# A change to a kernel

A Trainium2 kernel in raw Bass. Each change is traced through the code before it is run; then its result is given, and at the end why.

## The inputs

From the reference program:

~~~python
kernel_name = 'mk_gnn_preln_d2_gnn_r32_e39a25'
~~~

The reference program's inputs, by name, type and shape:

~~~text
x: float32 [3125, 128]
src: int32 [103125]
dst: int32 [103125]
edge_attr_64: float32 [103125, 64]
L0_gnn_W1: float32 [128, 256]
L0_gnn_a_src1: float32 [256]
L0_gnn_a_dst1: float32 [256]
L0_gnn_b1: float32 [256]
L0_gnn_W2: float32 [256, 128]
L0_gnn_a_src2: float32 [128]
L0_gnn_a_dst2: float32 [128]
L0_gnn_b2: float32 [128]
L1_gnn_W: float32 [128, 128]
L1_gnn_att_src: float32 [128]
L1_gnn_att_dst: float32 [128]
L1_gnn_bias: float32 [128]
L1_gnn_We: float32 [64, 128]
L1_gnn_be: float32 [128]
~~~

## The kernel

This version passes the check below. Parts that the changes do not touch are left out, as marked.

~~~python
from contextlib import ExitStack
import concourse.bass as bass
from concourse import mybir
def gat_stack_kernel(nc, x, edges, W1, a_src1, a_dst1, b1, W2, a_src2, a_dst2, b2,
                     W3, a_src3, a_dst3, b3, out):
    fp32, bf16 = mybir.dt.float32, mybir.dt.bfloat16
    i32, u8 = mybir.dt.int32, mybir.dt.uint8
    ALU, ACT, AX = mybir.AluOpType, mybir.ActivationFunctionType, mybir.AxisListType
    MAX_OVER_PARTITIONS = bass.bass_isa.ReduceOp.max
    N, D = x.shape
    E = edges.shape[0]
    H1 = W1.shape[1]
    KH = H1 // 128
    P = 125
    T = N // P
# ... lines 16 to 18 left out
    WG = NW // P
    TW = P // WQ
    SLOTS = 256
# ... lines 22 to 29 left out
    CT = 5
    NC = T // CT
    CD = CT * P
    CW = CD // WQ
    RING = 8
    LEAD = 5
    HW = D + 1
    AW = D + 2
    EX = EP + T
    U = 10
    EPS, SLOPE = 1e-5, 0.2
    SPAN_LIMIT = 100.0
    MAGIC = 12582912.0
    assert T * P == N and NW * WQ == N and WG * P == NW and EP * P == E and NS * SAMPLE == EP
    assert EX % U == 0 and WC == P
    WP = -(-P // PAIR) * PAIR
    SPLIT = (0, 26, 52, 78, 102, P)
    WMAX = 26
    COLS = 128
    OH = COLS * WMAX * KC
# ... lines 50 to 55 stand in the diff
            return ctx.enter_context(nc.sbuf_tensor(name, shape, dt))
        def sem(name):
            return ctx.enter_context(nc.semaphore(name))
        C = sb("C", [P, NW * WC], u8)
        C5 = C[:, :].rearrange("p (c t n) -> p c t n", c=NC, t=T)
        xr = sb("xr", [P, T, D])
        hA = sb("hA", [P, T, HW])
        hB = sb("hB", [128, T * HW])
        hB3 = hB[0:P, :].rearrange("p (t f) -> p t f", f=HW)
        iota_t = hB[:, 0:COLS * LANES // 2].bitcast(bf16).rearrange("p (c n) -> p c n", c=COLS)
        scratch = sb("scratch", [128, 2 * OH])
        edge_sb = sb("edge_sb", [P, EP, 2], i32)
        gathered = sb("gathered", [P, WG, SLOTS * 2], i32)
        gath4 = gathered[:, :, :].rearrange("p g (e c) -> p g e c", c=2)
        key_lo = sb("key_lo", [128, WG, WP, KC], bf16)
        key_col = sb("key_col", [128, WG, WP, KC], bf16)
        ident = sb("ident", [128, 128])
# ... lines 73 to 95 left out
        fast = sb("fast", [1, 1], i32)
# ... lines 97 to 118 left out
        b_rest = sb("b_rest", [P, T])
        shift = sb("shift", [P, 1])
        g_row = sb("g_row", [P, T])
        r_src = sb("r_src", [P, T])
        r_inv = sb("r_inv", [P, T])
        e_src = sb("e_src", [P, T])
        back_fast = sb("back_fast", [P, T])
        mu = sb("mu", [P, CT])
        e_top = sb("e_top", [P, CT])
        m_top = sb("m_top", [P, CT])
        uv = sb("uv", [P, 2, CT])
        back = sb("back", [P, CT])
        kappa = sb("kappa", [P, T])
        zk = sb("zk", [P, 3, CT])
# ... lines 133 to 138 stand in the diff
        NSL = WG * SLOTS
        def slot_plane(at):
            return scratch[0:P, at:at + NSL].rearrange("p (g e) -> p g e", g=WG)
        k_hi, k_lo, k_dl, k_ok = (slot_plane(OH + i * NSL) for i in range(4))
        k_in = slot_plane(0)
        hot_lo = [sc_b[:, 2 * i * OH:(2 * i + 1) * OH].rearrange("p (g c n) -> p g c n", c=COLS, n=LANES) for i in range(2)]
        hot_col = [sc_b[:, (2 * i + 1) * OH:(2 * i + 1) * OH + P * WMAX * KC].rearrange("p (g c n) -> p g c n", c=P, n=LANES)
                   for i in range(2)]
        g_lo, g_col, g_hi, g_dst, g_win, g_shift = (scratch[0:P, i * EX:(i + 1) * EX] for i in range(6))
        g_at = 6 * EX
        g_iota = scratch[0:P, g_at:g_at + WQ * WC]
        g_plane = scratch[0:P, g_at + 640:g_at + 640 + WQ * WC]
        g_hot = scratch[0:P, g_at + 1280:g_at + 1280 + U * 3 * P].bitcast(bf16).rearrange(
            "p (u k c) -> p u k c", u=U, k=6)
        ring = [scratch[0:P, i * CD:(i + 1) * CD] for i in range(RING + 1)]
        slot = [ring[s % RING if s < T - 1 else RING] for s in range(T)]
        side = scratch[0:P, (RING + 1) * CD:(RING + 2) * CD]
        at = (RING + 2) * CD
        top_a = scratch[0:P, at:at + CD]
        rest_sb = scratch[0:P, at + CD:at + 2 * CD]
        side_b = rest_sb
        at += 2 * CD
        raw = scratch[0:P, at:at + CT * HW].rearrange("p (t f) -> p t f", f=HW)
        at += CT * HW
        agg = scratch[0:P, at:at + CT * D].rearrange("p (t f) -> p t f", f=D)
        at += CT * D
        gn = scratch[0:P, at:at + CT * D].rearrange("p (t f) -> p t f", f=D)
        at += CT * D
        featT = scratch[0:D, at:at + CD]
        at += CD
        h1T = scratch[:, at:at + KH * CD].rearrange("p (k n) -> p k n", k=KH)
        at += KH * CD
        side_c = scratch[0:P, at:at + CD]
        at += CD
        wide = (side, side_c)
        assert at <= 2 * OH and g_at + 1280 + U * 3 * P <= 2 * OH and NS * NW <= 4 * OH
        ps = ctx.enter_context(nc.psum_tensor("ps", [128, 8 * 512], fp32))
        def tiles(at, n=CT, width=P, rows=P):
            return ps[0:rows, at:at + 128 * n].rearrange("p (t c) -> p t c", c=128)[:, :, 0:width]
        def acc_at(t):
            return 512 * (t // 3) + HW * (t % 3)
        ROWU, TOP1, TOP0, WORK, NEW = 1024, 1664, 2304, 3072, 3072
        ROWV = TOP1
        def work_at(i):
            return WORK + 128 * i
# ... lines 184 to 239 left out
        mode_ready = sem("mode_ready")
# ... lines 241 to 247 left out
        raw_used = sem("raw_used")
# ... lines 249 to 256 left out
        top_max = [sem(f"top_max{L}") for L in range(3)]
# ... lines 258 to 260 left out
        exps_ready = sem("exps_ready")
        rinv_ready = sem("rinv_ready")
        h_scaled = [sem(f"h_scaled{L}") for L in range(3)]
        prod_done = [sem(f"prod_done{L}") for L in range(3)]
        over_done = [sem(f"over_done{L}") for L in range(3)]
        rowmax_ok = [sem(f"rowmax_ok{L}") for L in range(3)]
        pool_done = [sem(f"pool_done{L}") for L in range(3)]
        uv_ready = [sem(f"uv_ready{L}") for L in range(3)]
        e_ready = [sem(f"e_ready{L}") for L in range(3)]
        mx_done = [sem(f"mx_done{L}") for L in range(3)]
        p_ready = [sem(f"p_ready{L}") for L in range(3)]
        rz_ready = sem("rz_ready")
        feat_T = sem("feat_T")
        feat_sb = sem("feat_sb")
        h1_ps = sem("h1_ps")
        h1_half = sem("h1_half")
# ... lines 277 to 282 stand in the diff
        res_lin = sem("res_lin")
        g_ready = sem("g_ready")
        y_ready = sem("y_ready")
        out_done = sem("out_done")
        rest_in = sem("rest_in")
        rest_e = sem("rest_e")
        rest_mx = sem("rest_mx")
        rest_p = sem("rest_p")
        rest_pe = sem("rest_pe")
        N_WEIGHTS, N_CONSTS = 15, 7
        EARLY = 3
        AHEAD = 5
        SUMS_AT = 0
# ... lines 296 to 302 stand in the diff
        STATS = (15, 16)
        POST_POOL = [((12, 0),), ((12, 2), (17, 3)), ((12, 0), (15, 1), (18, 2))]
        POST_PE = [(12, 15, 21), (18, None, 21), (None, None, None)]
        POST_ACT = [(16, 19, 24), (19, 22, 24), (None, None, None)]
        REST_PE, REST_ACT = 18, 21
        LAYERS = 3
        FEAT_AT = (4, 4, 4, 4, 3)
        h_of = [hA[:, :, :], hB3, hA[:, :, :]]
        new_of = [hB3, hA[:, :, :], None]
        def step_no(L, c, s):
            return (L * NC + c) * T + s
        def in_layer(c, s):
            return c * T + s
        POOL_S = (3, 5, 7, 9, 11, 14, 16, 18, 20, 22)
        NP = len(POOL_S)
# ... lines 318 to 324 left out
        def pool_no(c, s):
            return c * NP + pool_before(s)
        def prod_no(c, s):
            return c * (T - NP) + s - pool_before(s)
        block = ctx.enter_context(nc.Block())
        @block.sync
        def _(sp):
            sp.dma_start(edge_sb[:, :, :], edges.rearrange("(p k) c -> p k c", p=P)).then_inc(edges_in, 16)
            sp.dma_start(xr[:, :, :], x_v).then_inc(x_in, 16)
            sp.dma_start(w1[:, :], W1).then_inc(weights_in, 16)
            sp.dma_start(w2[:, :, 0:D], W2.rearrange("(k p) f -> p k f", p=128)).then_inc(weights_in, 16)
            sp.dma_start(w3[:, 0:D], W3).then_inc(weights_in, 16)
            for k in range(KH):
                sp.dma_start(b1c[:, k:k + 1], b1[128 * k:128 * (k + 1)].unsqueeze(1)).then_inc(weights_in, 16)
            for i, a in enumerate((a_src1, a_dst1)):
                for k in range(KH):
                    sp.dma_start(av1[:, k, i:i + 1], a[128 * k:128 * (k + 1)].unsqueeze(1)).then_inc(weights_in, 16)
            for v, pair in ((av2, (a_src2, a_dst2)), (av3, (a_src3, a_dst3))):
                for i, a in enumerate(pair):
                    sp.dma_start(v[:, i:i + 1], a.unsqueeze(1)).then_inc(weights_in, 16)
            sp.dma_start(b2r[:, :], b2.unsqueeze(0).broadcast_to([P, D])).then_inc(weights_in, 16)
            sp.dma_start(b3r[:, :], b3.unsqueeze(0).broadcast_to([P, D])).then_inc(weights_in, 16)
            sp.wait_ge(flag_ok, 1)
            with sp.If(sp.value_load(general[0:1, 0:1], min_val=0, max_val=1)):
                with sp.Fori(0, P) as b:
                    first = sp.snap(b * WQ * WQ)
                    sp.wait_ge(gen_plane, b + 1)
                    sp.dma_start(rest_d[:, :, bass.ds(first, WQ * WQ)],
                                 g_plane.rearrange("p (t d) -> p t d", t=T)).then_inc(gen_stored, 16)
            def rest_loads(L, c):
                with sp.If(sp.value_load(general[0:1, 0:1], min_val=0, max_val=1)):
                    sp.wait_ge(gen_stored, 16 * P + 1)
                    with sp.Fori(0, T) as s:
                        tile, first = sp.snap(s + 0), sp.snap(c * CD)
                        sp.wait_ge(rest_pe, step_no(L, c, s) + 1)
                        sp.wait_ge(counts_done, 1)
                        sp.dma_start(rest_sb, rest_d[:, bass.ds(tile, 1), bass.ds(first, CD)].rearrange(
                            "p t d -> p (t d)")).then_inc(rest_in, 16)
# ... lines 363 to 375 stand in the diff
        def _(pool):
            g = nc.gpsimd
            g.iota(win_dst, [[WQ, NW]], 0, channel_multiplier=0,
                   allow_small_or_imprecise_dtypes=True).then_inc(consts, 1)
            g.iota(win_base[:, :], [[WQ * P, WG]], 0, channel_multiplier=WQ,
                   allow_small_or_imprecise_dtypes=True).then_inc(consts, 1)
            g.iota(gath4[:, :, REAL:SLOTS, :], [[WQ * P, WG], [1, WQ], [0, 2]], 0,
                   channel_multiplier=WQ).then_inc(consts, 1)
            g.memset(ident[:, :], 1.0).then_inc(consts, 1)
            pool.wait_ge(consts, 4)
            g.affine_select(out=ident[:, :], in_=ident[:, :], compare_op=ALU.is_equal, fill=0.0, base=0,
                            pattern=[[-1, 128]], channel_multiplier=1).then_inc(consts, 1)
            g.memset(neghalf[:, :], -0.5).then_inc(consts, 1)
            g.iota(numbers[:, :], [[1, P]], 0, channel_multiplier=0,
# ... lines 390 to 394 left out
            for i in range(WG):
                g.indirect_dma_start(gathered[:, i, 0:2 * REAL], None, edges,
# ... lines 397 to 410 left out
            def blocks(L, c, s0, s1):
                for s in POOL_S:
                    if s0 <= s < s1:
                        n, A = pool_no(c, s), slot[s]
                        pool.wait_ge(rowmax_ok[L], n + 1)
                        g.tensor_tensor(A, A, wide[n % 2], ALU.mult).then_inc(pool_done[L], 1)
            def residual(c):
                pool.wait_ge(rz_ready, NC + c + 1)
                g.tensor_tensor(agg, raw[:, :, 0:D], rz[:, :].unsqueeze(2).broadcast_to([P, CT, D]),
                                ALU.mult).then_inc(raw_used, 1)
                pool.wait_ge(raw_used, NC + c + 2)
                xc = xr[:, c * CT:(c + 1) * CT, :]
                g.tensor_tensor(xc, xc, agg, ALU.add).then_inc(x_ready, 1)
            def scaled_sums(c):
                pool.wait_ge(rz_ready, c + 1)
                pool.wait_ge(feat_T, c)
                g.tensor_tensor(agg, raw[:, :, 0:D], rz[:, :].unsqueeze(2).broadcast_to([P, CT, D]),
                                ALU.mult).then_inc(raw_used, 1)
            def result(c, part):
                n = (LAYERS - 1) * NC + c
                xc = xr[:, c * CT:(c + 1) * CT, :]
                if part == 0:
                    pool.wait_ge(rz_ready, n + 1)
                    g.tensor_tensor(agg, raw[:, :, 0:D], rz[:, :].unsqueeze(2).broadcast_to([P, CT, D]),
                                    ALU.mult).then_inc(raw_used, 1)
                elif part == 1:
                    pool.wait_ge(raw_used, n + 2)
                    g.tensor_tensor(xc, xc, agg, ALU.add).then_inc(res_lin, 1)
                else:
                    pool.wait_ge(res_lin, c + 1)
                    g.tensor_tensor(xc, xc, b3r[:, :].unsqueeze(1).broadcast_to([P, CT, D]),
                                    ALU.add).then_inc(y_ready, 1)
            def post(L, c, part):
# ... lines 444 to 449 left out
                else:
                    pool.wait_ge(ln_stats, c + 2)
                    pool.wait_ge(g_ready, c)
# ... lines 453 to 456 left out
            g.tensor_tensor(xr[:, :, :], xr[:, :, :], b2r[:, :].unsqueeze(1).broadcast_to([P, T, D]),
# ... lines 458 to 460 left out
            def steps(L, fast):
                for c in range(NC):
                    s = 0
                    for at_, part in POST_POOL[L]:
                        if fast:
# ... lines 466 to 469 left out
                    if fast:
                        blocks(L, c, s, T)
            for L in range(LAYERS):
                if L:
                    extremes(L)
                pool.wait_ge(mode_ready, L + 1)
                with pool.If(pool.value_load(fast[0:1, 0:1], min_val=0, max_val=1)):
                    steps(L, True)
                with pool.Else():
# ... lines 479 to 484 left out
        def _(dve):
# ... lines 486 to 516 left out
            v.tensor_tensor(k_dl, dst, win_base[:, :].unsqueeze(2).broadcast_to([P, WG, SLOTS]),
# ... lines 518 to 532 left out
            def one_hots(t, part=None):
# ... lines 534 to 541 left out
                for n, (hot, key, m) in enumerate(((hot_lo[i], key_lo, COLS), (hot_col[i], key_col, P))):
# ... lines 543 to 545 left out
                    last = v.tensor_tensor(hot[:, g0:g1, :, :],
                                           keys.unsqueeze(2).broadcast_to([128, g1 - g0, m, LANES]),
                                           iota_t[:, 0:m, :].unsqueeze(1).broadcast_to([128, g1 - g0, m, LANES]), ALU.is_equal)
# ... lines 549 to 564 left out
            def scalars(L):
# ... lines 566 to 568 left out
                v.tensor_scalar(a_leak[:, :], a, SLOPE, None, ALU.mult)
                dve.wait_ge(extg_ready, L + 1)
                half = (1.0 - SLOPE) / 2
                v.tensor_scalar(sig_a[:, :], most, half, None, ALU.mult).then_inc(scal_lin, 1)
                v.tensor_scalar(tau_a[:, :], most, -0.7, None, ALU.mult).then_inc(scal_lin, 1)
                v.tensor_scalar(b_cut[:, :], b, least, 1.0 - SLOPE, ALU.min, ALU.mult).then_inc(scal_lin, 1)
                dve.wait_ge(scal_lin, n + 1)
                v.scalar_tensor_tensor(sigma[:, :], least, -half, sig_a[:, :], ALU.mult, ALU.add).then_inc(sig_ready, 1)
                dve.wait_ge(scal_lin, n + 3)
                v.scalar_tensor_tensor(tau[:, :], least, 0.3, tau_a[:, :], ALU.mult, ALU.add).then_inc(sig_ready, 1)
                v.tensor_tensor(span[:, 0:1], most, least, ALU.add).then_inc(scal_lin, 1)
                v.tensor_scalar(b_low[:, :], b, least, None, ALU.subtract)
                dve.wait_ge(scal_lin, n + 4)
                v.tensor_scalar(is_fast[:, 0:1], span[:, 0:1], SPAN_LIMIT, covers[:, :], ALU.is_le,
# ... lines 583 to 588 stand in the diff
                dve.wait_ge(scal_lin, n + 7)
                v.tensor_scalar(a_unit[:, :], a, least, span[:, 2:3], ALU.add, ALU.mult).then_inc(scal_ready, 1)
                dve.wait_ge(scal_ready, L + 1)
            def layer_vectors(L, part):
                if part == 0:
                    dve.wait_ge(sig_ready, 2 * L + 2)
                    v.tensor_tensor(shift[:, :], sigma[:, :], tau[:, :], ALU.add).then_inc(prep_lin, 1)
                    v.tensor_tensor(b_rest[:, :], ab[L][:, :, 1], b_cut[:, :], ALU.subtract).then_inc(prep_lin, 1)
                elif part == 1:
                    v.tensor_scalar(is_fast[:, 1:2], is_fast[:, 0:1], -1.0, None, ALU.mult)
                    dve.wait_ge(exps_ready, 2 * L + 1)
                    v.reciprocal(r_inv[:, :], r_src[:, :]).then_inc(rinv_ready, 1)
                else:
                    dve.wait_ge(prep_lin, 2 * L + 2)
# ... lines 603 to 614 left out
            def general_counts():
                dve.wait_ge(flag_ok, 1)
                with dve.If(dve.value_load(general[0:1, 0:1], min_val=0, max_val=1)):
# ... lines 618 to 642 left out
                    for part in range(NC):
                        with dve.Fori(0, T) as j:
                            b = dve.snap(j + part * T)
                            with dve.Fori(0, HAND) as i:
# ... lines 647 to 669 left out
            def top_step(L, c, s):
# ... lines 671 to 674 left out
                top = ps[0:P, at_:at_ + CD]
# ... lines 676 to 690 left out
            def join_tops(L, c):
                dve.wait_ge(top_done[L], c * (T + 1) + T)
                v.tensor_tensor(top_a, top_a, ps[0:P, TOP0:TOP0 + CD], ALU.max).then_inc(top_done[L], 1)
            def maxima(L, c, part):
                n = L * NC + c
                tc = bass.ds(c * CT, CT)
                if part == 0:
                    dve.wait_ge(top_T[L], c + 1)
                    v.tensor_reduce(mu[:, :], tiles(WORK), AX.X, ALU.max).then_inc(top_max[L], 1)
                elif part == 1:
                    dve.wait_ge(top_max[L], c + 1)
# ... lines 702 to 714 left out
            def sums_inverse(L, c, part):
                n = L * NC + c
                z, r = zk[:, 1, :] if L == LAYERS - 1 else zk[:, 0, :], zk[:, 2, :]
# ... lines 718 to 722 left out
                elif part == 1:
                    dve.wait_ge(z_lin, 3 * n + 1)
                    if L == LAYERS - 1:
# ... lines 726 to 730 left out
                else:
                    dve.wait_ge(z_lin, 3 * n + 3)
                    if L or not (isinstance(c, int) and c == 0):
                        dve.wait_ge(raw_used, n + 1)
                    v.tensor_tensor(rz[:, :], r, scale, ALU.mult).then_inc(rz_ready, 1)
            def residual(c):
# ... lines 737 to 741 left out
                last.then_inc(raw_used, 1)
            def statistics(c):
                if c < NC - 1:
                    dve.wait_ge(x_ready, c + 1)
                else:
                    dve.wait_ge(raw_used, NC + c + 2)
# ... lines 748 to 756 left out
            def after_sums(L, c, s):
                if s in Z_AT:
                    sums_inverse(L, c, Z_AT.index(s))
                if L == 1:
                    if s == STATS[0]:
                        statistics(c)
                    if s == STATS[1]:
                        aggregate(c)
            def rest_steps(L, c):
                with dve.If(dve.value_load(general[0:1, 0:1], min_val=0, max_val=1)):
                    with dve.Fori(0, T) as s:
# ... lines 768 to 773 left out
            def careful_chunk(L, c, first):
# ... lines 775 to 784 left out
                for s in range(T):
# ... lines 786 to 790 left out
                    if not first:
                        after_sums(L, c - 1, s)
                    if s == LEAD - 1:
                        rest_steps(L, c)
            def product(L, c, s):
# ... lines 796 to 799 left out
                v.scalar_tensor_tensor(slot[s].rearrange("p (t n) -> p t n", n=P), tiles(ROWU), r_src[:, s:s + 1],
                                       C5[:, c, s, :].rearrange("p (t n) -> p t n", n=P),
                                       ALU.max, ALU.mult).then_inc(prod_done[L], 1)
            def fast_chunk(L, c):
                for s in range(T):
# ... lines 805 to 811 left out
                    if c:
                        if s in CHAIN_AT:
                            maxima(L, c - 1, CHAIN_AT.index(s))
                        after_sums(L, c - 1, s)
# ... lines 816 to 818 left out
            def last_sums(L):
                for part in range(3):
                    sums_inverse(L, NC - 1, part)
                if L == 0:
                    dve.wait_ge(rz_ready, NC)
                    dve.wait_ge(feat_T, NC - 1)
                    v.tensor_tensor(agg, raw[:, :, 0:D], rz[:, :].unsqueeze(2).broadcast_to([P, CT, D]),
                                    ALU.mult).then_inc(raw_used, 1)
# ... lines 827 to 830 left out
            for L in range(LAYERS):
# ... lines 832 to 837 left out
                dve.wait_ge(mode_ready, L + 1)
                with dve.If(dve.value_load(fast[0:1, 0:1], min_val=0, max_val=1)):
# ... lines 840 to 846 left out
                with dve.Else():
# ... lines 848 to 854 left out
        def _(act):
            a_ = nc.scalar
            for one in (raw_used, kappa_ready, *half_out, gen_out, gen_mm, gen_stored, rest_pe):
                act.sem_inc(one, 1)
            act.wait_ge(prep_T, 1)
            a_.activation(w1T[:, :, :], ps[:, PREP:PREP + KH * 128].rearrange("p (k f) -> p k f", k=KH), ACT.Copy)
            a_.activation(w2T[:, :, :], ps[:, PREP + 256:PREP + 512].rearrange("p (k f) -> p k f", k=KH), ACT.Copy)
            a_.activation(w3T[:, :], ps[:, PREP + 512:PREP + 640], ACT.Copy).then_inc(prep_sb, 1)
            act.wait_ge(prep_v, 1)
            a_.activation(w1v[:, :], ps[:, VEC:VEC + 2], ACT.Copy)
            for k in range(KH):
                a_.activation(w2[:, k, D:AW], ps[:, VEC + 2 + 2 * k:VEC + 4 + 2 * k], ACT.Copy)
            a_.activation(w3[:, D:AW], ps[:, VEC + 6:VEC + 8], ACT.Copy).then_inc(prep_done, 1)
            for i, (key, minus) in enumerate(((key_lo, 0.0), (key_col, -1.0))):
                act.wait_ge(keys_T, i + 1)
                for k in range(KC):
                    last = a_.activation(key[:, :, 0:P, k],
                                         tiles(KEYS[i] + 128 * WG * k, WG, rows=128), ACT.Copy, bias=minus)
# ... lines 873 to 875 left out
            for t in range(T):
                last = a_.activation(hA[:, t, 0:D], xr[:, t, :], ACT.Relu, bias=nbias[:, t:t + 1],
                                     scale=rstd[:, t:t + 1])
            last.then_inc(g0_ready, 1)
            def counts_out(c, j):
                first, n = SPLIT[j], SPLIT[j + 1] - SPLIT[j]
                for i, (w0, w1_, at_) in enumerate(HALF):
# ... lines 883 to 885 left out
                    a_.activation(C5[:, c, :, rows].rearrange("p t (w q) -> p t w q", q=WQ),
                                  tiles(at_, w1_ - w0).rearrange("p w (t q) -> p t w q", q=WQ),
                                  ACT.Copy).then_inc(half_out[i], 1)
            def features_out(c):
# ... lines 890 to 892 left out
                a_.activation(featT0[:, 0:4 * P].rearrange("p (t n) -> p t n", n=P), tiles(G0T[0], 4, rows=D), ACT.Copy)
                a_.activation(featT0[:, 4 * P:CT * P], ps[0:D, G0T[4]:G0T[4] + P], ACT.Copy).then_inc(g0_sb, 1)
                if c == NC - 1:
                    act.wait_ge(ab0_ps, NC)
                    a_.activation(ab[0][:, :, :], ps[0:P, AB0:AB0 + 2 * T].rearrange("p (t i) -> p t i", i=2),
                                  ACT.Copy).then_inc(ab_ready, 1)
            def layer_exps(L):
                act.wait_ge(sig_ready, 2 * L + 2)
                a_.activation(r_src[:, :], ab[L][:, :, 0], ACT.Exp, bias=sigma[:, :],
                              scale=-(1.0 - SLOPE)).then_inc(exps_ready, 1)
                a_.activation(g_row[:, :], b_cut[:, :], ACT.Exp, bias=sigma[:, :])
                a_.activation(e_src[:, :], ab[L][:, :, 0], ACT.Exp, bias=tau[:, :]).then_inc(exps_ready, 1)
# ... lines 905 to 911 left out
            def exps(A, B, a, al, out_sem):
                a_.activation(A.rearrange("p (t n) -> p t n", n=P), tiles(ROWU), ACT.Exp, bias=a)
                a_.activation(B.rearrange("p (t n) -> p t n", n=P), tiles(ROWV), ACT.Exp,
                              bias=al).then_inc(out_sem, 1)
            def rest_steps(L, c):
                act.wait_ge(flag_ok, 1)
                with act.If(act.value_load(general[0:1, 0:1], min_val=0, max_val=1)):
                    act.wait_ge(pe_done[L], in_layer(c, LEAD))
                    with act.Fori(0, T) as s:
# ... lines 921 to 923 left out
            def move_sums(L, c, halves=True):
                n = L * NC + c
                act.wait_ge(raw_used, n + 1)
# ... lines 927 to 930 left out
                a_.activation(raw[:, 0:3, :], acc3[0], ACT.Copy).then_inc(raw_half, 1)
                if halves:
                    act.wait_ge(pe_done[L], in_layer(c, T))
                a_.activation(raw[:, 3:CT, :], acc3[1], ACT.Copy).then_inc(raw_ready, 1)
            def factors(L, c):
                act.wait_ge(back_ready, L * NC + c + 1)
                a_.activation(kappa[:, bass.ds(c * CT, CT)], back[:, :], ACT.Exp).then_inc(kappa_ready, 1)
            def copy_featT(L, c):
                act.wait_ge(feat_T, L * NC + c + 1)
                a_.activation(featT.rearrange("p (t n) -> p t n", n=P), tiles(WORK, rows=D),
                              ACT.Copy).then_inc(feat_sb, 1)
            def hidden(c):
                act.wait_ge(h1_ps, c + 1)
                for k in range(KH):
                    a_.activation(h1T[:, k, 0:4 * P].rearrange("p (t n) -> p t n", n=P),
                                  tiles(work_at(4 * k), 4, rows=128), ACT.Relu, bias=b1c[:, k:k + 1]).then_inc(h1_half, 1)
            def hidden_rest(c):
                act.wait_ge(h1_rest, c + 1)
                for k in range(KH):
                    last = a_.activation(h1T[:, k, 4 * P:CT * P], ps[0:128, work_at(k):work_at(k) + P], ACT.Relu,
                                         bias=b1c[:, k:k + 1])
                last.then_inc(h1_sb, 1)
            def new_features(L, c):
                act.wait_ge(new_ps, L * NC + c + 1)
                for i, (t0, t1) in enumerate(((0, 3), (3, CT))):
                    tc = bass.ds(c * CT + t0, t1 - t0)
                    a_.activation(new_of[L][:, tc, 0:D], new3[i][:, :, 0:D], ACT.Copy)
                    last = a_.activation(ab[L + 1][:, tc, :], new3[i][:, :, D:AW], ACT.Copy)
                last.then_inc(new_sb, 1)
            def normalise(c):
                act.wait_ge(ln_ready, c + 2)
                act.wait_ge(feat_T, NC + c)
                for t in range(CT):
                    one = bass.ds(c * CT + t, 1)
                    last = a_.activation(gn[:, t, :], xr[:, one, :].rearrange("p o f -> p (o f)"), ACT.Relu,
                                         bias=nbias[:, t:t + 1], scale=rstd[:, t:t + 1])
                last.then_inc(g_ready, 1)
            def after_sums(L, c, s):
                if s == POST_ACT[L][0]:
                    if L == 1:
                        normalise(c)
                    if L == 0:
                        copy_featT(L, c)
                if s == POST_ACT[L][1]:
                    if L == 0:
                        hidden(c)
                    if L == 1:
                        copy_featT(L, c)
                if L == 0 and s == REST_ACT:
                    hidden_rest(c)
                if s == POST_ACT[L][2]:
                    new_features(L, c)
            def careful_chunk(L, c, first):
                act.wait_ge(rows_ready[L], c + 1)
                for s in range(T):
                    n = in_layer(c, s)
                    if not (first and s < LEAD):
                        act.wait_ge(pe_done[L], n - (LEAD - 1))
                    if s or not first:
                        act.wait_ge(p_ready[L], in_layer(c, s))
                    exps(slot[s], side, ab[L][:, s, 0:1], a_leak[:, s:s + 1], e_ready[L])
                    if s == 0:
                        factors(L, c)
                    if not first:
                        if s == SUMS_AT:
                            move_sums(L, c - 1, False)
                        after_sums(L, c - 1, s)
                    if s == LEAD - 1:
                        rest_steps(L, c)
# ... lines 1000 to 1006 stand in the diff
                if k > 1:
                    act.wait_ge(pool_done[L], k - 1)
                a_.activation(wide[k % 2], C5[:, c, s, :], ACT.Copy)
# ... lines 1010 to 1021 stand in the diff
            def fast_chunk(L, c):
                for s in range(T):
                    if c == 0 and s + FIRST < T:
                        scale_features(L, s + FIRST)
                    if c:
                        if s == SUMS_AT:
                            move_sums(L, c - 1)
                        if s == KAPPA_AT:
                            factors(L, c - 1)
# ... lines 1031 to 1038 stand in the diff
                act.wait_ge(exps_ready, 2 * L + 2)
                act.wait_ge(mode_ready, L + 1)
                with act.If(act.value_load(fast[0:1, 0:1], min_val=0, max_val=1)):
                    if L == 0:
                        act.wait_ge(half_out[0], T + 1)
                        act.wait_ge(half_out[1], T + 1)
                    a_.activation(h_of[L][:, :, D], e_src[:, :], ACT.Copy)
                    for s in range(FIRST):
# ... lines 1047 to 1053 stand in the diff
                    factors(L, NC - 1)
                with act.Else():
                    if L == 0:
                        act.wait_ge(counts_done, 1)
                    act.wait_ge(fast_ready, L + 1)
                    for c in range(NC):
                        careful_chunk(L, c, c == 0)
                    move_sums(L, NC - 1, False)
                if L == 0:
                    copy_featT(L, NC - 1)
                    hidden(NC - 1)
                    hidden_rest(NC - 1)
                if L == 1:
                    normalise(NC - 1)
                    copy_featT(L, NC - 1)
                if L < 2:
                    new_features(L, NC - 1)
                    act.wait_ge(new_sb, (L + 1) * NC)
                    act.sem_inc(ab_ready, 1)
        @block.tensor
        def _(pe):
            mm, tr = nc.tensor.matmul, nc.tensor.transpose
# ... lines 1076 to 1084 left out
            for k in range(KH):
                tr(ps[:, PREP + 128 * k:PREP + 128 * (k + 1)], w1[:, 128 * k:128 * (k + 1)], ident[:, :])
            for k in range(KH):
                tr(ps[:, PREP + 256 + 128 * k:PREP + 384 + 128 * k], w2[:, k, 0:D], ident[:, :])
            tr(ps[:, PREP + 512:PREP + 640], w3[:, 0:D], ident[:, :]).then_inc(prep_T, 1)
# ... lines 1090 to 1096 left out
            for i, key in enumerate((k_lo, k_hi)):
                pe.wait_ge(keys_ok, i + 1)
                for k in range(KC):
                    for g in range(WG):
                        n = KEYS[i] + 128 * (WG * k + g)
                        last = tr(ps[0:128, n:n + P], key[:, g, 128 * k:128 * (k + 1)], ident[0:P, 0:P])
# ... lines 1103 to 1124 left out
            def features(c):
# ... lines 1126 to 1129 left out
                for t in range(CT):
                    last = tr(ps[0:D, G0T[t]:G0T[t] + P], hA[:, c * CT + t, 0:D], ident[0:P, 0:P])
# ... lines 1132 to 1141 left out
            def general_counts():
                pe.wait_ge(flag_ok, 1)
                with pe.If(pe.value_load(general[0:1, 0:1], min_val=0, max_val=1)):
# ... lines 1145 to 1147 left out
                    with pe.Fori(0, P) as b:
# ... lines 1149 to 1151 left out
                        with pe.Fori(0, HAND) as i:
# ... lines 1153 to 1161 left out
            def top_transpose(L, c):
                pe.wait_ge(top_done[L], (c + 1) * (T + 1))
                if not (isinstance(c, int) and c == 0):
                    pe.wait_ge(top_max[L], c)
                for t in range(CT):
                    last = tr(ps[0:P, work_at(t):work_at(t) + P], top_a[:, P * t:P * (t + 1)], ident[0:P, 0:P])
                last.then_inc(top_T[L], 1)
            def careful_rows(L, c, first):
                pe.wait_ge(uv_ready[L], c + 1)
                if not first:
                    pe.wait_ge(e_ready[L], in_layer(c, 0))
                for i, at_ in enumerate((ROWU, ROWV)):
                    for t in range(CT):
                        last = tr(ps[0:P, at_ + 128 * t:at_ + 128 * t + P],
                                  uv[:, i, t:t + 1].broadcast_to([P, P]), ident[0:P, 0:P])
                last.then_inc(rows_ready[L], 1)
            def fast_rows(L, c):
                pe.wait_ge(exps_ready, 2 * L + 2)
                if c:
                    pe.wait_ge(prod_done[L], prod_no(c, 0))
                for t in range(CT):
                    if t == CT - 1 and c:
                        pe.wait_ge(top_done[L], c * (T + 1))
# ... lines 1185 to 1197 stand in the diff
                    if drained and t == 0:
                        pe.wait_ge(raw_half, drained)
                    if drained and t == 3:
                        pe.wait_ge(raw_ready, drained)
                    last = mm(ps[0:P, acc_at(t):acc_at(t) + HW], A[:, P * t:P * (t + 1)], feat,
                              start=opens and t in (0, 3), stop=closes, skip_group_check=True)
                last.then_inc(out_sem, 1)
            def last_products(L, c):
                for t0, t1, out_sem in ((0, 3, acc_half[L]), (3, CT, pe_done[L])):
                    for s in (T - 2, T - 1):
                        for t in range(t0, t1):
                            last = mm(ps[0:P, acc_at(t):acc_at(t) + HW], slot[s][:, P * t:P * (t + 1)],
                                      h_of[L][:, s, :], start=False, stop=s == T - 1, skip_group_check=True)
                        if t1 == CT:
                            last.then_inc(out_sem, 1)
                    if t1 < CT:
                        last.then_inc(out_sem, 1)
            def rest_steps(L, c):
                with pe.If(pe.value_load(general[0:1, 0:1], min_val=0, max_val=1)):
                    with pe.Fori(0, T) as s:
# ... lines 1218 to 1228 stand in the diff
            def hidden(c):
                pe.wait_ge(feat_sb, c + 1)
                for k in range(KH):
                    for t in range(4):
                        o = work_at(4 * k + t)
                        last = mm(ps[:, o:o + P], w1[:, 128 * k:128 * (k + 1)], featT[:, P * t:P * (t + 1)],
                                  start=True, stop=True, skip_group_check=True)
                last.then_inc(h1_ps, 1)
            def hidden_rest(c):
                pe.wait_ge(h1_half, KH * c + 1)
                for k in range(KH):
                    o = work_at(k)
                    last = mm(ps[:, o:o + P], w1[:, 128 * k:128 * (k + 1)], featT[:, P * 4:P * CT],
                              start=True, stop=True, skip_group_check=True)
                last.then_inc(h1_rest, 1)
            def new_features(L, c):
                if L == 0:
                    pe.wait_ge(h1_sb, c + 1)
                else:
                    pe.wait_ge(feat_sb, NC + c + 1)
                for t in range(CT):
                    o = ps[0:P, new_at(t):new_at(t) + AW]
                    if L == 0:
                        for k in range(KH):
                            last = mm(o, h1T[:, k, P * t:P * (t + 1)], w2[:, k, :], start=(k == 0),
                                      stop=(k == KH - 1))
# ... lines 1255 to 1269 stand in the diff
                if not first:
                    pe.wait_ge(e_ready[L], in_layer(c, 0))
                    if L < 2:
                        pe.wait_ge(new_sb, L * NC + c - 1)
                top_transpose(L, c)
                careful_rows(L, c, first)
                if not first:
                    pe.wait_ge(raw_ready, L * NC + c)
                for at_, n in ((0, 3 * HW), (512, 2 * HW)):
                    mm(ps[0:P, at_:at_ + n], zeros[:, 0:P], zeros[:, 0:n], start=True, stop=False,
                       skip_group_check=True)
                for s in range(T):
                    pe.wait_ge(p_ready[L], in_layer(c, s) + 1)
                    products(slot[s], h_of[L][:, s, :], pe_done[L], False, s == T - 1)
                    if s == LEAD - 1:
                        rest_steps(L, c)
                    if not first:
                        after_sums(L, c - 1, s, c)
            def fast_chunk(L, c):
                for s in range(T):
                    if s in POOL_S:
                        pe.wait_ge(pool_done[L], pool_no(c, s) + 1)
                    else:
                        pe.wait_ge(prod_done[L], prod_no(c, s) + 1)
                    if c == 0:
                        pe.wait_ge(h_scaled[L], s + 1)
                    if s < T - 2:
                        products(slot[s], h_of[L][:, s, :], pe_done[L], s == 0, False,
                                 L * NC + c if c and s == 0 else 0)
                    elif s == T - 1:
                        last_products(L, c)
                    if c:
# ... lines 1302 to 1319 stand in the diff
                else:
                    pe.wait_ge(half_out[0], T + 1)
                    pe.wait_ge(half_out[1], T + 1)
                pe.wait_ge(mode_ready, L + 1)
# ... lines 1324 to 1330 stand in the diff
                    if L == 0:
                        general_counts()
                        pe.wait_ge(counts_done, 1)
                    for c in range(NC):
                        careful_chunk(L, c, c == 0)
                if L == 0:
                    feat_transposes(L, NC - 1, agg, raw_used, NC + 1, NC - 1)
                    hidden(NC - 1)
                    hidden_rest(NC - 1)
                if L == 1:
                    feat_transposes(L, NC - 1, gn, g_ready, NC, NC - 1)
                if L < 2:
                    new_features(L, NC - 1)
def kernel(**inputs):
# ... lines 1345 to 1360 left out
    aps = {n: nc.dram_tensor("in_" + n, a.shape, mb.dt.from_np(a.dtype), kind="ExternalInput").ap()
           for n, a in arrays.items()}
    out = nc.dram_tensor("out", inputs["x"].shape, mb.dt.float32, kind="ExternalOutput").ap()
# ... lines 1364 to 1366 left out
~~~

## The check

Each version is built for the chip and then run in the instruction-level simulator with its race detector on. The run must end, and the outputs must be finite and agree with the reference within bounds. A version can fail by a data race, a semaphore race, a deadlock, NaN or inf, wrong values, a read of memory that it has not written, or a refusal by the build. The simulator fills memory that was never written with NaN and refuses most reads of bytes that still belong to an earlier tile. The race detector takes semaphore waits and drains, with what follows from them, as order. Queue order serves between TensorE's matmuls and transposes, except in the row-tile case below; on another engine it does not order a compute instruction's write after an earlier compute instruction's read, whatever the distance. It also counts as data races, when nothing orders them, two engines on one PSUM bank and 32-partition quadrant, reads included; two matmuls from different row tiles of one tiling mode into one bank and quadrant; and two Pool instructions in which different Q7 cores both read or both write the same 16 partitions, the cores being counted from each operand's start partition. A wait on an engine's compute instruction covers its earlier compute instructions. Most reads of SBUF or PSUM bytes last written under another tensor's name are refused, padding included.

## Change 1, to the kernel above

~~~diff
--- before.py
+++ after.py
@@ -50,6 +50,7 @@
     x_v = x.rearrange("(t p) f -> p t f", p=P)
     out_v = out.rearrange("(t p) f -> p t f", p=P)
     rest_d = nc.dram_tensor("count_rest", (P, T, N), fp32).ap()
+    g_d = nc.dram_tensor("g_lines", (3, T * P), fp32).ap()
     ctx = ExitStack()
     with ctx:
         def sb(name, shape, dt=fp32):
@@ -133,6 +134,7 @@
         rz = sb("rz", [P, CT])
         featT0 = sb("featT0", [D, CT * P])
         ga = [gathered[:, :, :].rearrange("p g e -> p (g e)").bitcast(fp32)[:, i * CD:(i + 1) * CD] for i in range(2)]
+        g_lines = gathered[0:T, :, :].rearrange("p g e -> p (g e)").bitcast(fp32)[:, 2 * CD:2 * CD + P]
         sc_b = scratch[:, :].bitcast(bf16)
         win_dst = hA[:, :, :].rearrange("p t f -> p (t f)")[:, 0:NW]
         before = sc_b[0:P, 0:NS * NW].rearrange("p (k w) -> p k w", k=NS)
@@ -277,6 +279,10 @@
         h1_rest = sem("h1_rest")
         ga_rows = [sem(f"ga_rows{L}") for L in range(3)]
         ga_ready = [sem(f"ga_ready{L}") for L in range(3)]
+        ga_loaded = [sem(f"ga_loaded{L}") for L in range(3)]
+        lines_ready = [sem(f"lines_ready{L}") for L in range(3)]
+        lines_stored = [sem(f"lines_stored{L}") for L in range(3)]
+        mode_read = sem("mode_read")
         h1_sb = sem("h1_sb")
         new_ps = sem("new_ps")
         new_sb = sem("new_sb")
@@ -296,7 +302,6 @@
         CHAIN_AT = (4, 5, 6, 7)
         TOPS_PE, LAST_TOPS = 1, 24
         FIRST = 3
-        COPY_PE, COPY_ACT = 6, 8
         ROWS_PE = 22
         KAPPA_AT = 9
         Z_AT = (9, 10, 11)
@@ -363,13 +368,31 @@
             def store(c):
                 sp.wait_ge(y_ready, c + 1)
                 sp.dma_start(out_v[:, bass.ds(c * CT, CT), :], xr[:, bass.ds(c * CT, CT), :]).then_inc(out_done, 16)
-            for L in range(LAYERS - 1):
-                with sp.Fori(0, NC) as c:
-                    rest_loads(L, c)
-            for c in range(NC):
-                rest_loads(LAYERS - 1, c)
-                if c:
-                    store(c - 1)
+            def ga_load(L, c):
+                if c > 1:
+                    sp.wait_ge(over_done[L], pool_no(c - 1, 0))
+                    sp.wait_ge(ga_loaded[L], 16 * (c - 1))
+                sp.dma_start(ga[c % 2], g_d[L, c * CD:(c + 1) * CD].unsqueeze(0).broadcast_to([P, CD])
+                             ).then_inc(ga_loaded[L], 16)
+            for L in range(LAYERS):
+                sp.wait_ge(mode_ready, L + 1)
+                mode = sp.value_load(fast[0:1, 0:1], min_val=0, max_val=1)
+                sp.sem_inc(mode_read, 1)
+                with sp.If(mode):
+                    sp.wait_ge(lines_ready[L], 1)
+                    sp.dma_start(g_d[L, :].rearrange("(t p) -> t p", p=P), g_lines).then_inc(lines_stored[L], 16)
+                    sp.wait_ge(lines_stored[L], 16)
+                    ga_load(L, 1)
+                    for c in range(NC):
+                        if 0 < c < NC - 1:
+                            ga_load(L, c + 1)
+                        if L == LAYERS - 1 and c:
+                            store(c - 1)
+                with sp.Else():
+                    for c in range(NC):
+                        rest_loads(L, c)
+                        if L == LAYERS - 1 and c:
+                            store(c - 1)
             store(NC - 1)
             sp.wait_ge(out_done, 16 * NC)
         @block.gpsimd
@@ -583,6 +606,8 @@
                                 ALU.mult).then_inc(scal_lin, 1)
                 v.tensor_scalar(span[:, 1:2], span[:, 0:1], 1e-30, None, ALU.max).then_inc(scal_lin, 1)
                 dve.wait_ge(scal_lin, n + 5)
+                if L:
+                    dve.wait_ge(mode_read, L)
                 v.tensor_scalar(fast[:, :], is_fast[0:1, 0:1], 0.0, None, ALU.not_equal).then_inc(mode_ready, 1)
                 dve.wait_ge(scal_lin, n + 6)
                 v.reciprocal(span[:, 2:3], span[:, 1:2]).then_inc(scal_lin, 1)
@@ -1000,7 +1025,10 @@
             def row_maximum(L, c, s):
                 n, A = in_layer(c, s), slot[s]
                 k = pool_no(c, s)
-                act.wait_ge(ga_ready[L], c + 1)
+                if c:
+                    act.wait_ge(ga_loaded[L], 16 * c)
+                else:
+                    act.wait_ge(ga_ready[L], 1)
                 if c or s >= RING:
                     act.wait_ge(pe_done[L], n - RING if s < RING else n - (RING - 1))
                 a_.activation(A, ga[c % 2], ACT.Relu, bias=-1.0, scale=r_inv[:, s:s + 1]).then_inc(over_done[L], 1)
@@ -1010,12 +1038,10 @@
                 act.wait_ge(over_done[L], k + 1)
                 a_.activation(A, A, ACT.Identity, bias=r_src[:, s:s + 1],
                               scale=r_src[:, s:s + 1]).then_inc(rowmax_ok[L], 1)
-            def copy_rows(L, c):
-                act.wait_ge(ga_rows[L], c + 1)
-                if c > 1:
-                    act.wait_ge(over_done[L], pool_no(c - 1, 0))
-                a_.activation(ga[c % 2].rearrange("p (t n) -> p t n", n=P), tiles(WORK),
-                              ACT.Copy).then_inc(ga_ready[L], 1)
+            def copy_rows(L):
+                act.wait_ge(ga_rows[L], 1)
+                a_.activation(g_lines, ps[0:T, work_at(CT):work_at(CT) + P], ACT.Copy).then_inc(lines_ready[L], 1)
+                a_.activation(ga[0].rearrange("p (t n) -> p t n", n=P), tiles(WORK), ACT.Copy).then_inc(ga_ready[L], 1)
             def scale_features(L, s):
                 a_.activation(h_of[L][:, s, 0:D], h_of[L][:, s, 0:D], ACT.Copy,
                               scale=e_src[:, s:s + 1]).then_inc(h_scaled[L], 1)
@@ -1031,8 +1057,6 @@
                         after_sums(L, c - 1, s)
                     if s in POOL_S:
                         row_maximum(L, c, s)
-                    if s == COPY_ACT and c < NC - 1:
-                        copy_rows(L, c + 1)
             for L in range(LAYERS):
                 if L:
                     layer_exps(L)
@@ -1047,7 +1071,7 @@
                         scale_features(L, s)
                     act.wait_ge(rinv_ready, L + 1)
                     if NP:
-                        copy_rows(L, 0)
+                        copy_rows(L)
                     for c in range(NC):
                         fast_chunk(L, c)
                     move_sums(L, NC - 1)
@@ -1185,13 +1209,11 @@
                     last = tr(ps[0:P, ROWU + 128 * t:ROWU + 128 * t + P],
                               g_row[:, c * CT + t:c * CT + t + 1].broadcast_to([P, P]), ident[0:P, 0:P])
                 last.then_inc(rows_ready[L], 1)
-            def copied_rows(L, c):
-                pe.wait_ge(exps_ready, 2 * L + 2)
-                if c > 1:
-                    pe.wait_ge(top_max[L], c - 1)
+            def copied_rows(L):
+                tr(ps[0:T, work_at(CT):work_at(CT) + P], g_row[:, :], ident[0:P, 0:P])
                 for t in range(CT):
                     last = tr(ps[0:P, work_at(t):work_at(t) + P],
-                              g_row[:, c * CT + t:c * CT + t + 1].broadcast_to([P, P]), ident[0:P, 0:P])
+                              g_row[:, t:t + 1].broadcast_to([P, P]), ident[0:P, 0:P])
                 last.then_inc(ga_rows[L], 1)
             def products(A, feat, out_sem, opens, closes, drained=0):
                 for t in range(CT):
@@ -1218,11 +1240,9 @@
                         pe.wait_ge(rest_p, step_no(L, c, s) + 1)
                         products(slot[LEAD - 1], h_of[L][:, bass.ds(s, 1), :].rearrange("p o f -> p (o f)"),
                                  rest_pe, False, False)
-            def feat_transposes(L, c, source, ready, n, maxima_of, rows_of=0):
+            def feat_transposes(L, c, source, ready, n, maxima_of):
                 pe.wait_ge(ready, n)
                 pe.wait_ge(top_max[L], maxima_of + 1)
-                if NP and rows_of:
-                    pe.wait_ge(ga_ready[L], rows_of)
                 for t in range(CT):
                     last = tr(ps[0:D, work_at(t):work_at(t) + P], source[:, t, :], ident[0:P, 0:P])
                 last.then_inc(feat_T, 1)
@@ -1255,15 +1275,15 @@
                     else:
                         last = mm(o, featT[:, P * t:P * (t + 1)], w3[:, :], start=True, stop=True)
                 last.then_inc(new_ps, 1)
-            def after_sums(L, c, s, maxima_of, rows_of=0):
+            def after_sums(L, c, s, maxima_of):
                 if L == 0 and s == POST_PE[L][0]:
-                    feat_transposes(L, c, agg, raw_used, c + 2, maxima_of, rows_of)
+                    feat_transposes(L, c, agg, raw_used, c + 2, maxima_of)
                 if L == 0 and s == POST_PE[L][1]:
                     hidden(c)
                 if L == 0 and s == REST_PE:
                     hidden_rest(c)
                 if L == 1 and s == POST_PE[L][0]:
-                    feat_transposes(L, c, gn, g_ready, c + 1, maxima_of, rows_of)
+                    feat_transposes(L, c, gn, g_ready, c + 1, maxima_of)
                 if L < 2 and s == POST_PE[L][2]:
                     new_features(L, c)
             def careful_chunk(L, c, first):
@@ -1302,18 +1322,16 @@
                         if s == TOPS_PE:
                             if L < 2 and c > 1:
                                 pe.wait_ge(new_sb, L * NC + c - 1)
-                            if NP:
-                                pe.wait_ge(ga_ready[L], min(c + 1, NC))
+                            if c == 1:
+                                pe.wait_ge(ga_ready[L], 1)
                             top_transpose(L, c - 1)
-                        after_sums(L, c - 1, s, c - 1, min(c + 2, NC))
+                        after_sums(L, c - 1, s, c - 1)
                     if s == ROWS_PE and c < NC - 1:
                         fast_rows(L, c + 1)
                     if s == LAST_TOPS and c == NC - 1:
                         if L < 2:
                             pe.wait_ge(new_sb, L * NC + NC - 1)
                         top_transpose(L, NC - 1)
-                    if NP and s == COPY_PE and c < NC - 1:
-                        copied_rows(L, c + 1)
             for L in range(LAYERS):
                 if L:
                     pe.wait_ge(new_sb, L * NC)
@@ -1324,7 +1342,7 @@
                 with pe.If(pe.value_load(fast[0:1, 0:1], min_val=0, max_val=1)):
                     fast_rows(L, 0)
                     if NP:
-                        copied_rows(L, 0)
+                        copied_rows(L)
                     for c in range(NC):
                         fast_chunk(L, c)
                 with pe.Else():
~~~

### Trace

1. The hunks in order.
- A DRAM tensor `g_d` of (3, T*P) fp32.
- `g_lines`, a view of `gathered`, partitions 0..T-1, words 2*CD to 2*CD+P.
- Semaphores `ga_loaded`, `lines_ready`, `lines_stored` (three each) and `mode_read`.
- `COPY_PE` and `COPY_ACT` go.
- The SP loop now branches on `fast`; `ga_load` fills `ga[c % 2]` by DMA.
- DVE waits `mode_read` before writing `fast`.
- `row_maximum` waits `ga_loaded` for c > 0.
- `copy_rows` and `copied_rows` run once a layer, with one more transpose at `work_at(CT)`.
- `feat_transposes`, `after_sums` and `fast_chunk` lose their `ga_ready` waits, except one at c == 1.

2. Sizes. P = 125 and CT = 5, so CD = 625. `POOL_S` has ten entries up to 22 and `LAST_TOPS` is 24. With T = 25, NC = 5 and NP = 10. WG = NW/125; with WQ = 5, NW = 625 and WG = 5, so `gathered` holds 5*512 = 2560 words per partition. `g_lines` occupies words 1250 to 1374, inside the row and clear of `ga[0]` (0–624) and `ga[1]` (625–1249).

3. Layout of the lines. `tr(ps[0:T, work_at(CT):work_at(CT) + P], g_row[:, :], ident[0:P, 0:P])` takes [125, 25] to [25, 125] by a 125-square identity: legal shapes, fp32 to PSUM. Row t holds `g_row[:, t]`. The store through `"(t p) -> t p"` puts `g_row[p, t]` at word 125t + p. The load of words 625c to 625c+624 gives tile t of chunk c at 125t: exactly what the removed broadcast transposes of column `c * CT + t` gave. The values agree.

4. PSUM place. `work_at(5)` = 3072 + 640 = 3712, words 3712–3836, in bank 7 (3584–4095). Tile 4 of the old rows, at 3584, was in bank 7 too. Is any earlier reader of bank 7 unordered? For L > 0 PE waits `new_sb` at L*NC, and for L = 0 both `half_out` counts. `fast_rows(L, 0)` then waits `exps_ready` 2L+2, which covers earlier ACT work such as the `ab[0]` copy, and it stands directly before `copied_rows(L)`. So dropping the `exps_ready` wait there loses nothing: `g_row` comes before the second `exps_ready` increment. All these transposes contract 125 rows, so no different row tiles arise.

5. ACT side. `act.wait_ge(ga_rows[L], 1)` meets the last transpose. The Trainium skill's TensorE page says that matmuls complete in program order, so the `work_at(5)` result is there too. ACT reads bank 7, writes `g_lines`, then reads banks 6 and 7 into `ga[0]`. Does PE write these banks meanwhile? Chunk 0 writes accumulators in banks 0 and 1 and `fast_rows(L, 1)` writes from `ROWU`. The first WORK write is `top_transpose(L, 0)` at c = 1, s = 1, after `ga_ready[L]` >= 1, which covers both ACT reads. Closed.

6. Earlier uses of `gathered`. For L = 0, the gathered edges feed DVE's keys. ACT waits `rinv_ready` before `copy_rows`, and that DVE instruction follows the key work, so those reads are covered. For `ga[1]`, SP waits `lines_ready[L]`, inheriting ACT's order. The name stays `gathered`, so no foreign-name read appears.

7. DMA chain by hand. SP waits `lines_ready` 1, stores, waits `lines_stored` 16, then issues `ga_load(L, 1)`. The store has landed before the DRAM read starts. At c = 1, `ga_load(2)` waits `over_done` >= `pool_no(1, 0)` = 10 and `ga_loaded` >= 16; it refills `ga[0]`, whose ten chunk-0 readers are then done. At c = 2, load 3 waits 20 and 32; at c = 3, load 4 waits 30 and 48. At c = 4 there is none. ACT needs 16, 32, 48 and 64. Only one load is in flight on `ga_loaded`, so the skill's DMA warning about two DMAs sharing a semaphore does not bite.

8. Reuse across layers. Can `ga[0]` be rewritten by ACT at L+1 while chunk 4's reads are open? ACT itself waits `over_done[L]` k+1 before each Identity, so its last read is complete; the DMA write was waited at 64. `ga[1]`, last read in chunk 3, is covered by `lines_ready[L+1]`. `g_lines` is rewritten after the previous store: SP waited `lines_stored` before the first load, and ACT waited for that load. Ordered.

9. Do stores stall the loads in layer 2? SP at c = 1 issues load 2, then `store(0)` waits `y_ready` 1, which Pool gives in chunk 1 from step 18. Load 3 is next, needing `over_done` 20, the end of chunk 1. At c = 2 `store(1)` needs chunk 2's work, which uses load 2, already issued. At c = 3 load 4 is issued before `store(2)`. No cycle.

10. The mode word. SP waits `mode_ready` L+1, loads `fast`, then increments `mode_read`. DVE waits `mode_read` >= L before the layer-L write, so the word cannot change under SP. For L = 1 SP has only to read layer 0's mode; for L = 2 it has to finish layer 0's branch and read layer 1's mode. Layer 0's loads wait only on layer-0 `over_done`, or in the careful branch on `rest_pe`. No cycle. The increment has one producer, so no semaphore race.

11. Careful mode. The Else branch keeps every `rest_loads` and store in the old order, with c a Python int as layer 2 already had. General counting makes a layer careful if `covers` does what the printed `is_fast` operand suggests; its origin is left out. The fast chunks of PE and ACT call no `rest_steps`, which agrees.

12. Removed PE waits. `ga_ready` kept PE off WORK while ACT read copied rows there; from chunk 1 none are written there. What remains? `top_transpose(L, c-1)` has `new_sb` for L < 2 and c > 1 and its own `top_max` wait, against DVE's `tiles(WORK)` read. `feat_transposes` has `top_max` at maxima_of+1. `hidden` waits `feat_sb`, and `new_features` waits `h1_sb` or `feat_sb`. In layer 2 only tops use WORK from chunk 1 on. `row_maximum` keeps its `pe_done` and `over_done` waits. All hazards keep a wait.

13. Build. Ten semaphores are added; the total is partly left out. `rest_loads` is unrolled fifteen times on SP instead of seven, with two snaps each; ACT and PE already unroll comparable branches. Nothing printed shows a limit reached.

14. Weighing: the riskiest new access is the DMA into `ga[c % 2]`, closed by `sp.wait_ge(over_done[L], pool_no(c - 1, 0))` on one side and `act.wait_ge(ga_loaded[L], 16 * c)` on the other. The `fast` reread is closed by `mode_read`. No fault was found, and the residue is the unseen count of semaphores and registers. The forecast is a pass.

Verdict before the run: it passes the check (chance of passing: 86 in 100).

### Result

The version passed the check. It also gave the right result on a Trainium2 chip.

## Why change 1 passed

A near version failed with a semaphore race:

~~~text
SemaphoreRace: SP (I-116) increments semaphore 221:ga_ready0 from 1 to 17 and is not ordered after Activation (I-7798)'s wait for it >= 1, which can be met by Activation (I-7792) (incremented it to 1) and also by this update: on hardware the wait may pass after either.
~~~

From that version to this one:

~~~diff
--- before.py
+++ after.py
@@ -280,4 +280,5 @@
         ga_rows = [sem(f"ga_rows{L}") for L in range(3)]
         ga_ready = [sem(f"ga_ready{L}") for L in range(3)]
+        ga_loaded = [sem(f"ga_loaded{L}") for L in range(3)]
         lines_ready = [sem(f"lines_ready{L}") for L in range(3)]
         lines_stored = [sem(f"lines_stored{L}") for L in range(3)]
@@ -371,6 +372,7 @@
                 if c > 1:
                     sp.wait_ge(over_done[L], pool_no(c - 1, 0))
+                    sp.wait_ge(ga_loaded[L], 16 * (c - 1))
                 sp.dma_start(ga[c % 2], g_d[L, c * CD:(c + 1) * CD].unsqueeze(0).broadcast_to([P, CD])
-                             ).then_inc(ga_ready[L], 16)
+                             ).then_inc(ga_loaded[L], 16)
             for L in range(LAYERS):
                 sp.wait_ge(mode_ready, L + 1)
@@ -1024,5 +1026,8 @@
                 n, A = in_layer(c, s), slot[s]
                 k = pool_no(c, s)
-                act.wait_ge(ga_ready[L], 16 * c + 1)
+                if c:
+                    act.wait_ge(ga_loaded[L], 16 * c)
+                else:
+                    act.wait_ge(ga_ready[L], 1)
                 if c or s >= RING:
                     act.wait_ge(pe_done[L], n - RING if s < RING else n - (RING - 1))
~~~

The easiest break is the handover of `ga[c % 2]`, filled by ACT for chunk 0 and by DMA for every later chunk. The near version counted both producers on `ga_ready[L]`: ACT's copy raised it to 1, the SP load by 16 more. Its message names SP's increment "from 1 to 17" as not ordered after an Activation wait for >= 1, a wait that ACT's own increment or the load's could meet. The waiting line is likely the near version's `act.wait_ge(ga_ready[L], 16 * c + 1)` at c = 0.

Here the load ends in `.then_inc(ga_loaded[L], 16)`, and `row_maximum` waits `ga_loaded[L]` at `16 * c` for c > 0 and `ga_ready[L]` at 1 for c = 0. Each semaphore then has one kind of producer. The rule is that an update which a `>=` wait did not count, but which could help to meet it, must be ordered after that wait or after the updates that it counted.

Within `ga_loaded` two loads could still overlap if nothing ordered them. `sp.wait_ge(ga_loaded[L], 16 * (c - 1))` lets the next load start only after the earlier one has landed, which fits the DMA page of the Trainium skill: completions of two DMAs in flight can fill one count early. Reuse of the buffer is kept by `sp.wait_ge(over_done[L], pool_no(c - 1, 0))`: 10, 20, 30 for loads 2, 3, 4.

The trace in hindsight. The forecast was right. Step 7 decided it: `ga_loaded` is waited at 16, 32, 48 and 64 with one load in flight; steps 3, 6, 8 and 10 cover the layout, `gathered` and `fast`.

Step 5 holds in "The first WORK write is `top_transpose(L, 0)` at c = 1, s = 1": with `ROWS_PE = 22`, `fast_rows(L, 1)` in chunk 0 comes earlier, but it writes `ROWU` tiles, words 1024 to 1660, in banks 2 and 3, not WORK. Step 10 goes too far with "only": the fast branch also waits `lines_ready`, `lines_stored` and `ga_loaded`, and `rest_loads` also waits `gen_stored` and `counts_done`. None of these waits for a later layer, so its conclusion stands.

Steps 2, 6, 11 and 13 rested on left-out lines: NW and WQ, the early readers of `gathered`, `covers`, and the semaphore total. The pass settles that the build accepts the added semaphores and the unrolled `rest_loads`.

To carry over. When a DMA takes over part of a buffer's refills from an engine, check that the DMA and the engine count on separate semaphores, or that each update which a `>=` wait does not count, but which could help to meet it, is ordered after that wait or after the updates that it counted, and that, where a wait takes less than the total of the DMAs on one semaphore, each next DMA is ordered after the last one's full count or after the wait for it.
